# A change to a kernel

A Trainium2 kernel in raw Bass for eight cores. Each change is traced through the code before it is run; then its result is given, and at the end why.

## The inputs

The reference program's inputs, by name, type and shape, before any split over the cores:

~~~text
x: float32 [32, 256, 256]
cond_1024: float32 [32, 256]
L0_cond_router_w: float32 [8, 256]
L0_cond_router_t_w: float32 [8, 256]
L0_cond_router_bias: float32 [8]
L0_cond_sw1: float32 [512, 256]
L0_cond_sw3: float32 [512, 256]
L0_cond_sw2: float32 [256, 512]
L0_cond_rw1: float32 [8, 128, 256]
L0_cond_rw2: float32 [8, 256, 128]
L1_cond_Wx: float32 [256, 256]
L1_cond_Wh: float32 [256, 256]
L1_cond_b: float32 [256]
~~~

## The kernel

This version passes the check below.

~~~python
import math
from contextlib import ExitStack
import concourse.bass as bass
from concourse import mybir
F32 = mybir.dt.float32
F32R = mybir.dt.float32r
F16 = mybir.dt.float16
ALU = mybir.AluOpType
ACT = mybir.ActivationFunctionType
AX = mybir.AxisListType
P = 128
CORES = 8
BATCH, TIME, DIM = 32, 256, 256
SEQS = BATCH // CORES
EXPERTS = 8
HIDDEN_SHARED = 512
KT = DIM // P
STEPS = 64
CHUNKS = TIME // STEPS
TOK = STEPS * SEQS
SHARED = HIDDEN_SHARED // P
BLOCKS = SHARED + EXPERTS
TILES = 2 * SHARED + EXPERTS
EPS = 1e-9
Z_SCALE = 2.0 ** 8
COND = 0
RW = COND + KT * SEQS
RT = RW + KT * EXPERTS
RB = RT + KT * EXPERTS
RANK = RB + EXPERTS
EYE = RANK + EXPERTS
WH = EYE + P
S_COLS = WH + KT * DIM
TILES_OF = TOK // P
ALL_TILES = CHUNKS * TILES_OF
ROUTE_TILES = [(0, TILES_OF), (TILES_OF, 2 * TILES_OF), (2 * TILES_OF, ALL_TILES)]
PASSES = len(ROUTE_TILES)
LATER_TILES = ALL_TILES - TILES_OF
LOGIT_OPS, ROUTER_OPS = 1, [22, 21, 21]
LOGIT_STEPS = range(1, 33, 4)
UP_BANKS = 3
UNITS = ("T0 T1 T2 T3 T4 T5 D0 T6 T7 D1 T8 D2 T9 D3 T10 T11 D4 T12 D5 T13 D6 T14 D7 T15 "
         "D8 D9 D10 D11").split()
UNIT_COLS = KT * P
UNIT_MMS = 6
CHUNK_MMS = len(UNITS) * UNIT_MMS
LOADS = [u.split() for u in ("T0", "T1", "T2 T3", "T4 T5", "T6 T7", "T8 T9", "D0 D1", "T10 T11", "D2 D3", "T12 T13",
                             "T14 T15", "D4 D5", "D6 D7", "D8 D9", "D10 D11")]
PLACES = [u for piece in LOADS for u in piece]
WX = len(PLACES) * UNIT_COLS
W_COLS = WX + KT * DIM
_ends = [0]
for _piece in LOADS:
    _ends.append(_ends[-1] + len(_piece) * UNIT_COLS)
PIECES = list(zip(_ends, _ends[1:])) + [(WX, W_COLS)]
X_AFTER = (5, 7, 11)
def place(unit):
    return PLACES.index(unit) * UNIT_COLS
FIRST_SPLITS = [(place(f"T{i}"), place(f"T{i}") + 2 * UNIT_COLS) for i in (4, 6, 8, 10, 12, 14, 0, 2)]
LATER_SPLITS = ([(place(f"D{b}"), place(f"D{b}") + UNIT_COLS) for b in range(BLOCKS)]
                + [(WX + k * DIM, WX + (k + 1) * DIM) for k in range(KT)])
SPLITS = FIRST_SPLITS + LATER_SPLITS
FIRST_X = 2
WHOLE_T = 4
EARLY_D = 6
GROUP = 16
GROUPS = STEPS // GROUP
ADD_SLOT = 3
TURN_STEP = 1
LOW_ROW = 32
BIAS_MMS = KT
INPUT_MMS = BIAS_MMS * 3 * KT
INPUT_LAG = 3
AHEAD, BEHIND = 2, 4
WARM_UPS = 9
def plan():
    blocks = [[], [-2] * AHEAD + [-1] * BEHIND] + [[] for _ in range(2, CHUNKS)]
    inputs = [[] for _ in range(CHUNKS)]
    idle = []
    c = 1
    for t in range(TIME - 1):
        free = RATE + (t < MORE_STEPS) - (t in LOGIT_STEPS)
        for n in range(1, CHUNKS):
            whole, lagged = len(blocks[n]) == CHUNK_MMS, blocks[n] and blocks[n][-1] + INPUT_LAG <= t
            if whole and len(inputs[n]) < (BIAS_MMS + INPUT_MMS if lagged else BIAS_MMS):
                inputs[n] += [t] * INPUT_RATE
                free -= INPUT_RATE
        for _ in range(free):
            if len(blocks[c]) == CHUNK_MMS and c + 1 < CHUNKS:
                c += 1
            (blocks[c] if len(blocks[c]) < CHUNK_MMS else idle).append(t)
    assert all(inputs[n][-1] <= n * STEPS - 3 for n in range(1, CHUNKS))
    return blocks, inputs, idle
RATE, INPUT_RATE = 3, 2
MORE_STEPS = 8
BLOCK_STEPS, INPUT_STEPS, IDLE_STEPS = plan()
def work_tables(c):
    pe, act, dve = {}, {}, {}
    tile_step = {}
    for mm, t in enumerate(BLOCK_STEPS[c]):
        unit, n = UNITS[mm // UNIT_MMS], mm % UNIT_MMS
        pe.setdefault(t, []).append((unit[0], int(unit[1:]), n))
        if unit[0] == "T" and n == UNIT_MMS - 1:
            tile_step[int(unit[1:])] = t
    made = []
    for b in range(BLOCKS):
        if b < SHARED:
            gate, value = tile_step[2 * b], tile_step[2 * b + 1]
            act.setdefault(gate + 1, []).append(("squash", b))
            dve.setdefault(gate + 2, []).append(("half", b))
            made.append(max(gate + 3, value + 1))
        else:
            tile = tile_step[b + SHARED]
            act.setdefault(tile + 1, []).append(("squash", b))
            dve.setdefault(tile + 2, []).append(("half", b))
            made.append(tile + 3)
        dve.setdefault(made[b], []).append(("product", b))
    for b in range(BLOCKS):
        split = made[b] + (2 if made[b] + 1 in act else 1)
        act.setdefault(split, []).append(("high", b))
        dve.setdefault(split + 1, []).append(("low", b))
    last = BLOCK_STEPS[c][-1]
    for k in range(KT):
        dve.setdefault(last + 1 + k, []).append(("residual", k))
        act.setdefault(last + 2 + k, []).append(("high_x1", k))
        dve.setdefault(last + 3 + k, []).append(("low_x1", k))
    for n, t in enumerate(INPUT_STEPS[c]):
        pe.setdefault(t, []).append(("I", n, 0))
    return pe, act, dve
PE_WORK, ACT_WORK, DVE_WORK = zip(*([{}] * 3 if c == 0 else work_tables(c) for c in range(CHUNKS)))
def later_tables():
    wants = [(("split", len(FIRST_SPLITS) + b), BLOCK_STEPS[1][UNITS.index(f"D{b}") * UNIT_MMS])
             for b in range(EARLY_D, BLOCKS)]
    wants += [(("split", len(FIRST_SPLITS) + BLOCKS + k), INPUT_STEPS[1][BIAS_MMS]) for k in range(KT)]
    wants += [(("part_x", (c - FIRST_X) * KT + k), BLOCK_STEPS[c][0]) for c in range(FIRST_X, CHUNKS) for k in range(KT)]
    act, dve = {}, {}
    t = 0
    for what, by in wants:
        while (any(t in ACT_WORK[c] for c in range(CHUNKS)) or any(t + 1 in DVE_WORK[c] for c in range(CHUNKS))
               or (t + 1) % GROUP == ADD_SLOT):
            t += 1
        assert t + 2 <= by, (what, t, by)
        act[t], dve[t + 1] = what, what
        t += 1
    return act, dve
def routing_steps():
    steps = [LOGIT_STEPS[-1] + 2]
    t = steps[0] + 2
    while len(steps) < ROUTER_OPS[-1]:
        busy = (any(t in DVE_WORK[c] for c in range(CHUNKS)) + (t in DVE_LATER) + (t % GROUP == ADD_SLOT))
        steps += [t] * (2, 1, 0, 0)[busy]
        t += 1
    return steps
FIRST_PE = (
    "T0 T1 time_bias logits0 T2 T3 T4 T5 T6 T7 T8 T9 D0 D1 T10 T11 turn_gates0 D2 T12 T13 spread0 spread1 spread2 "
    "D3 T14 T15 left4 spread3 left5 left6 logits1 left7 left8 left9 left10 left11 right4 right5 right6 "
    "right7 right8 start right9 right10 right11 inputs"
).split()
FIRST_ACT = (
    "x0 squash0 split0 scores0 squash1 split1 squash2 split2 squash3 split3 squash4 split4 squash5 split5 squash6 "
    "squash7 squash8 squash9 bias squash10 wh squash11 wx x1 split6 split7 scores1 split8 split9 split10 split11 split12 split13"
).split()
FIRST_DVE = (
    "low_x0 half0 product0 cond pick time_bias first_route0 low0 first_route1 first_route2 first_route3 "
    "first_route4 half1 first_route5 first_route6 product1 low1 first_route7 first_route8 half2 "
    "first_route9 first_route10 product2 low2 first_route11 first_route12 half3 first_route13 first_route14 "
    "product3 low3 first_route15 first_route16 first_route17 first_route18 first_route19 first_route20 "
    "first_route21 half4 low4 half5 split_gates low5 half6 half7 product4 product5 half8 product6 half9 product7 bias product8 "
    "half10 product9 half11 product10 product11 wh later_route0 later_route1 later_route2 later_route3 later_route4 later_route5 "
    "later_route6 later_route7 residual0 later_route8 later_route9 later_route10 later_route11 later_route12 "
    "later_route13 later_route14 residual1 later_route15 later_route16 later_route17 later_route18 later_route19 "
    "later_route20 low_x1 low6 low7 low8 low9 low10 low11 low12 low13"
).split()
def parted(step):
    what = step.rstrip("0123456789")
    return what, int(step[len(what):] or 0)
ACT_LATER, DVE_LATER = later_tables()
ROUTING_STEPS = routing_steps()
LAST_TURN = ROUTING_STEPS[-1] + 1
def moe_rnn(nc, x_in, w_in, s_in, b_in, scratch, out):
    with ExitStack() as ctx:
        def sb(name, shape, dt=F32):
            return ctx.enter_context(nc.sbuf_tensor(name, shape, dt))
        def pb(name, shape):
            return ctx.enter_context(nc.psum_tensor(name, shape, F32))
        def sem(name):
            return ctx.enter_context(nc.semaphore(name))
        probe = sb("probe", [P, 1])
        w_raw = sb("w_raw", [P, W_COLS])
        w_hi = sb("w_hi", [P, W_COLS], F32R)
        w_lo = sb("w_lo", [P, W_COLS], F32R)
        small = sb("small", [P, S_COLS])
        x = sb("x", [P, CHUNKS, KT, TOK])
        x_hi = sb("x_hi", [P, CHUNKS, KT, TOK], F32R)
        x_lo = sb("x_lo", [P, CHUNKS, KT, TOK], F32R)
        x1 = [sb(f"x1_{p}", [P, KT, TOK]) for p in range(2)]
        x1_hi = sb("x1_hi", [P, KT, TOK], F32R)
        x1_lo = sb("x1_lo", [P, KT, TOK], F32R)
        gate_bc = [sb(f"gate_bc{p}", [P, TOK // P, EXPERTS, P]) for p in range(2)]
        g = [sb(f"g{i}", [P, TOK]) for i in range(BLOCKS)]
        hs_first = sb("hs_first", [P, BLOCKS, TOK])
        u = [sb(f"u{i}", [P, TOK]) for i in range(2)]
        hs = [sb(f"hs{i}", [P, TOK]) for i in range(4)]
        hs_hi = [sb(f"hs_hi{i}", [P, TOK], F32R) for i in range(6)]
        hs_lo = [sb(f"hs_lo{i}", [P, TOK], F32R) for i in range(6)]
        cond_t = sb("cond_t", [P, KT, P])
        cond_s = sb("cond_s", [P, KT * SEQS])
        wh_hi = sb("wh_hi", [P, KT * DIM], F16)
        wh_lo = sb("wh_lo", [P, KT * DIM], F16)
        state_parts = [sb(f"state_parts{i}", [P, KT, 2 * SEQS], F16) for i in range(4)]
        b_raw = sb("b_raw", [LOW_ROW + 1, DIM])
        b_parts = sb("b_parts", [P, DIM], F32R)
        ones = sb("ones", [P, TOK], F32R)
        t_bias = sb("t_bias", [P, EXPERTS])
        comb_t = [None] + [sb(f"comb_t{i}", [(b - a) * EXPERTS, P]) for i, (a, b) in list(enumerate(ROUTE_TILES))[1:]]
        per_token = {n: sb(n, [P, CHUNKS * TOK // P, EXPERTS])
                     for n in ("logit", "score", "sel", "hit", "first", "mask", "comb")}
        per_tile = {n: sb(n, [P, CHUNKS * TOK // P]) for n in ("top", "den")}
        gate_twice = sb("gate_twice", [P, TOK // P, LOW_ROW + EXPERTS])
        gate_parts = sb("gate_parts", [LOW_ROW + EXPERTS, TOK], F32R)
        pick = sb("pick", [LOW_ROW + EXPERTS, EXPERTS], F32R)
        rec = [pb(f"rec{p}", [P, 512]) for p in range(2)]
        spare = [pb(f"spare{i}", [P, 512]) for i in range(2)]
        up = [pb(f"up{i}", [P, 512]) for i in range(UP_BANKS)]
        acc = pb("acc", [P, KT, TOK])
        turned, bias_bank = [spare[1], up[2], rec[1]], rec[0]
        turned_gates = [rec[0], spare[0], rec[1][:, TOK:]]
        first_gates = turned_gates[0]
        first_sums = [acc[:, 0, :], rec[1][:, 0:TOK]]
        h = [bank_[:, :].rearrange("p (m n) -> p m n", m=KT) for bank_ in (spare[1], spare[0])]
        spread = [bank_[:, n * TOK:(n + 1) * TOK] for bank_ in (rec[0], *spare, rec[0])
                  for n in range(2)]
        probe_set = sem("probe_set")
        small_loaded = sem("small_loaded")
        wh_loaded = sem("wh_loaded")
        b_loaded = sem("b_loaded")
        x_loaded = [sem(f"x_loaded{c}") for c in range(CHUNKS)]
        w_loaded = [sem(f"w_loaded{i}") for i in range(len(PIECES))]
        comb_stored = sem("comb_stored")
        picks_made = sem("picks_made")
        picks_cleared = sem("picks_cleared")
        gate_twice_cleared = sem("gate_twice_cleared")
        gate_hi_done = sem("gate_hi_done")
        gate_lo_done = sem("gate_lo_done")
        gate_spread = sem("gate_spread")
        gate_loaded = [sem(f"gate_loaded{c}") for c in range(CHUNKS)]
        out_stored = sem("out_stored")
        w_hi_done = sem("w_hi_done")
        w_lo_done = sem("w_lo_done")
        wx_scaled = sem("wx_scaled")
        x_hi_done = sem("x_hi_done")
        x_lo_done = sem("x_lo_done")
        t_bias_done = sem("t_bias_done")
        t_bias_copied = sem("t_bias_copied")
        logits_done = sem("logits_done")
        score_done = sem("score_done")
        router_step = [sem(f"router_step{i}") for i in range(PASSES)]
        left_done = sem("left_done")
        comb_turned = [sem(f"comb_turned{i}") for i in range(PASSES)]
        comb_copied = sem("comb_copied")
        up_done = sem("up_done")
        act_done = sem("act_done")
        half_done = sem("half_done")
        hs_done = sem("hs_done")
        hs_hi_done = sem("hs_hi_done")
        hs_lo_done = sem("hs_lo_done")
        block_done = sem("block_done")
        x1_done = sem("x1_done")
        x1_hi_done = sem("x1_hi_done")
        x1_lo_done = sem("x1_lo_done")
        input_done = sem("input_done")
        cond_tiled = sem("cond_tiled")
        cond_scaled = sem("cond_scaled")
        wh_hi_done = sem("wh_hi_done")
        wh_lo_done = sem("wh_lo_done")
        b_cleared = sem("b_cleared")
        ones_set = sem("ones_set")
        b_hi_done = sem("b_hi_done")
        b_lo_done = sem("b_lo_done")
        first_high_done = sem("first_high_done")
        z_done = sem("z_done")
        h_hi_done = sem("h_hi_done")
        h_done = sem("h_done")
        h_lo_done = sem("h_lo_done")
        out_done = sem("out_done")
        block = ctx.enter_context(nc.Block())
        def z(t, m=None, steps=1):
            bank, at = rec[(t // STEPS) % 2], (t % STEPS) * SEQS
            if m is not None:
                return bank[:, m * TOK + at:m * TOK + at + steps * SEQS]
            return bank[:, 0:KT * TOK].rearrange("p (m n) -> p m n", m=KT)[:, :, at:at + SEQS]
        def state(t, steps=1):
            at = (t % GROUP) * SEQS
            return h[(t // GROUP) % 2][:, :, at:at + steps * SEQS]
        def high_part(t):
            return state_parts[(t - 1) % 4][:, :, SEQS:2 * SEQS]
        def low_part(t):
            return state_parts[t % 4][:, :, 0:SEQS]
        def up_bank(c, tile):
            return up[(c * TILES + tile) % UP_BANKS][:, 0:TOK]
        def piece_of(col):
            return next(i for i, (a, b) in enumerate(PIECES) if a <= col < b)
        def splits_to(col):
            return next(i for i, (a, b) in enumerate(SPLITS) if a <= col < b) + 1
        def x_parts_to(c, k):
            return c + 1 if c < FIRST_X else FIRST_X + (c - FIRST_X) * KT + k + 1
        @block.sync
        def _(sp):
            def load_x(c):
                sp.dma_start(x[:, c], x_in[c]).then_inc(x_loaded[c], 16)
            def load_w(n):
                a, b = PIECES[n]
                sp.dma_start(w_raw[:, a:b], w_in[a * P:b * P].rearrange("(p n) -> p n", p=P)).then_inc(w_loaded[n], 16)
            load_x(0)
            for n in range(len(PIECES)):
                load_w(n)
                for c, after in enumerate(X_AFTER):
                    if n == after:
                        load_x(c + 1)
            sp.dma_start(small[:, WH:], s_in[:, WH:]).then_inc(wh_loaded, 16)
            sp.wait_ge(b_cleared, 2)
            for row in (0, LOW_ROW):
                sp.dma_start(b_raw[row:row + 1, :], b_in).then_inc(b_loaded, 16)
            def gates_out(i):
                a, b = ((n - TILES_OF) * EXPERTS for n in ROUTE_TILES[i])
                sp.wait_ge(comb_copied, i)
                sp.dma_start(scratch[a:b, :], comb_t[i][:, :]).then_inc(comb_stored, 16)
                sp.wait_ge(comb_stored, 16 * i)
            def gates_in(c):
                rows = scratch[(c - 1) * 2 * EXPERTS:c * 2 * EXPERTS, :].rearrange("(o r) n -> o (r n)", o=1)
                sp.dma_start(gate_bc[c % 2][:, :, :, :].rearrange("p s e n -> p (s e n)"),
                             rows.broadcast_to([P, EXPERTS * TOK])).then_inc(gate_loaded[c], 16)
            def store(c, k, cols):
                sp.dma_start(out[:, c, k, cols], x1[c % 2][:, k, cols]).then_inc(out_stored, 16)
            gates_out(1)
            gates_in(1)
            gates_out(2)
            gates_in(2)
            for c in range(CHUNKS - 1):
                if 1 <= c and c + 2 < CHUNKS:
                    sp.wait_ge(hs_done, (c + 1) * BLOCKS)
                    gates_in(c + 2)
                sp.wait_ge(out_done, (c + 1) * GROUPS)
                for k in range(KT):
                    store(c, k, slice(0, TOK))
            late = TOK - GROUP * SEQS
            sp.wait_ge(out_done, CHUNKS * GROUPS - 1)
            for k in range(KT):
                store(CHUNKS - 1, k, slice(0, late))
            sp.wait_ge(out_done, CHUNKS * GROUPS)
            store(CHUNKS - 1, slice(0, KT), slice(late, TOK))
            sp.wait_ge(out_stored, 16 * (KT * CHUNKS + 1))
        @block.tensor
        def _(pe):
            def mm(dst, w, v, start=False, stop=False):
                return pe.matmul(dst, w, v, start=start, stop=stop, skip_group_check=True)
            def time_bias():
                pe.wait_ge(cond_tiled, 1)
                for k in range(KT):
                    ins = mm(bias_bank[:, 0:EXPERTS], cond_t[:, k, :],
                             small[:, RT + k * EXPERTS:RT + (k + 1) * EXPERTS], k == 0, k == KT - 1)
                ins.then_inc(t_bias_done, 1)
            def logits(c):
                if c == 0:
                    pe.wait_ge(small_loaded, 16)
                if c > 0:
                    pe.wait_ge(x_loaded[c], 16)
                if c == 1:
                    pe.wait_ge(half_done, SHARED + 7)
                for i in range(TILES_OF):
                    for k in range(KT):
                        ins = mm(turned[c][:, i * EXPERTS:(i + 1) * EXPERTS], x[:, c, k, i * P:(i + 1) * P],
                                 small[:, RW + k * EXPERTS:RW + (k + 1) * EXPERTS], i == 0 and k == 0)
                ins.then_inc(logits_done, 1)
            def later_logit(n):
                tile, k = divmod(n, KT)
                c, i = 2 + tile // TILES_OF, tile % TILES_OF
                if tile % TILES_OF == 0 and k == 0:
                    pe.wait_ge(x_loaded[c], 16)
                ins = mm(turned[2][:, tile * EXPERTS:(tile + 1) * EXPERTS], x[:, c, k, i * P:(i + 1) * P],
                         small[:, RW + k * EXPERTS:RW + (k + 1) * EXPERTS], n == 0)
                if n == len(LOGIT_STEPS) - 1:
                    ins.then_inc(logits_done, 1)
            def turn_gates(i):
                pe.wait_ge(router_step[i], ROUTER_OPS[i])
                if i == 0:
                    pe.wait_ge(t_bias_copied, 1)
                    for n in range(TILES_OF):
                        ins = pe.transpose(first_gates[0:LOW_ROW + EXPERTS, n * P:(n + 1) * P], gate_twice[:, n, :],
                                           small[:, EYE:EYE + P])
                else:
                    a, b = ROUTE_TILES[i]
                    if i == 1:
                        pe.wait_ge(hs_done, SHARED + 4)
                    ins = pe.transpose(turned_gates[i][0:(b - a) * EXPERTS, 0:P],
                                       per_token["comb"][:, a:b, :].rearrange("p t e -> p (t e)"),
                                       small[:, EYE:EYE + P])
                ins.then_inc(comb_turned[i], 1)
            def spread_gates(n):
                if n == 0:
                    pe.wait_ge(picks_made, 2)
                    pe.wait_ge(gate_lo_done, 1)
                if n == 3:
                    pe.wait_ge(hs_done, SHARED + 2)
                for e in (2 * n, 2 * n + 1):
                    rows = pick[:, e:e + 1].broadcast_to([LOW_ROW + EXPERTS, P])
                    ins = mm(spread[e], rows, gate_parts[:, :], e % 2 == 0, True)
                ins.then_inc(gate_spread, 1)
            def high_ready(col):
                pe.wait_ge(w_hi_done, splits_to(col))
            def low_ready(col):
                pe.wait_ge(w_lo_done, splits_to(col))
            def up_wait(c, i):
                back, prev = divmod(c * TILES + i - UP_BANKS, TILES)
                if c == 1 and i == 1:
                    pe.wait_ge(router_step[1], LOGIT_OPS)
                if back >= 0:
                    if prev >= 2 * SHARED:
                        pe.wait_ge(half_done, back * BLOCKS + prev - SHARED + 1)
                    elif prev % 2:
                        pe.wait_ge(hs_done, back * BLOCKS + prev // 2 + 1)
                    else:
                        pe.wait_ge(half_done, back * BLOCKS + prev // 2 + 1)
            def up_whole(i):
                up_wait(0, i)
                col = place(f"T{i}")
                pe.wait_ge(w_loaded[piece_of(col)], 16)
                if i == 0:
                    pe.wait_ge(x_loaded[0], 16)
                for k in range(KT):
                    ins = mm(up_bank(0, i), w_raw[:, col + k * P:col + (k + 1) * P], x[:, 0, k, :], k == 0, k == KT - 1)
                ins.then_inc(up_done, 1)
            def up_mm(c, i, n):
                part, k = divmod(n, KT)
                if n == 0:
                    up_wait(c, i)
                col = place(f"T{i}") + k * P
                if i == (WHOLE_T if c == 0 else 0):
                    if part == 0 and (k == 0 or c >= FIRST_X):
                        pe.wait_ge(x_hi_done, x_parts_to(c, k))
                    if part == 1 and (k == 0 or c >= FIRST_X):
                        pe.wait_ge(x_lo_done, x_parts_to(c, k))
                if (c == 0 or c == 1 and i < WHOLE_T) and k == 0:
                    if part == 0:
                        high_ready(col)
                    if part == 2:
                        low_ready(col)
                w = w_lo if part == 2 else w_hi
                v = x_lo if part == 1 else x_hi
                ins = mm(up_bank(c, i), w[:, col:col + P], v[:, c, k, :], n == 0, n == UNIT_MMS - 1)
                if n == UNIT_MMS - 1:
                    ins.then_inc(up_done, 1)
            def down_whole(b, halves):
                pe.wait_ge(hs_done, b + 1)
                col = place(f"D{b}")
                pe.wait_ge(w_loaded[piece_of(col)], 16)
                for m in halves:
                    ins = mm(first_sums[m], w_raw[:, col + m * P:col + (m + 1) * P], hs_first[:, b, :],
                             b == 0, b == BLOCKS - 1)
                    if m == 0 and b == BLOCKS - 1:
                        ins.then_inc(left_done, 1)
                    if m == KT - 1:
                        ins.then_inc(block_done, 1)
            def down_mm(c, b, n):
                part, m = divmod(n, KT)
                col = place(f"D{b}") + m * P
                if n == 0:
                    pe.wait_ge(hs_hi_done, (c - 1) * BLOCKS + b + 1)
                    if b == 0:
                        pe.wait_ge(x1_done, c * KT)
                if c == 1 and part == 0 and m == 0:
                    high_ready(col)
                if c == 1 and part == 1 and m == 0:
                    low_ready(col)
                if part == 2 and m == 0:
                    pe.wait_ge(hs_lo_done, (c - 1) * BLOCKS + b + 1)
                w = w_lo if part == 1 else w_hi
                v = hs_lo[b % 6] if part == 2 else hs_hi[b % 6]
                ins = mm(acc[:, m, :], w[:, col:col + P], v[:, :], b == 0 and n == 0, b == BLOCKS - 1 and part == 2)
                if n == UNIT_MMS - 1:
                    ins.then_inc(block_done, 1)
            def bias_mm(c, m):
                if c == 1 and m == 0:
                    pe.wait_ge(comb_copied, PASSES - 1)
                if c == 0 and m == 0:
                    pe.wait_ge(ones_set, 1)
                    pe.wait_ge(b_lo_done, 1)
                    pe.wait_ge(hs_done, BLOCKS)
                mm(rec[c % 2][:, m * TOK:(m + 1) * TOK], b_parts[:, m * P:(m + 1) * P], ones[:, :], m == 0)
            def input_whole(k):
                if k == 0:
                    pe.wait_ge(wx_scaled, 1)
                pe.wait_ge(x1_done, k + 1)
                for m in range(KT):
                    col = WX + k * DIM + m * P
                    ins = mm(rec[0][:, m * TOK:(m + 1) * TOK], w_raw[:, col:col + P], x1[0][:, k, :])
                if k == KT - 1:
                    ins.then_inc(input_done, 1)
            def input_mm(c, n):
                k, part, m = n // (3 * KT), n // KT % 3, n % KT
                col = WX + k * DIM + m * P
                if part == 0 and m == 0:
                    if c == 1:
                        low_ready(col)
                    pe.wait_ge(x1_hi_done, (c - 1) * KT + k + 1)
                if part == 2 and m == 0:
                    pe.wait_ge(x1_lo_done, (c - 1) * KT + k + 1)
                w = w_lo if part == 1 else w_hi
                v = x1_lo if part == 2 else x1_hi
                ins = mm(rec[c % 2][:, m * TOK:(m + 1) * TOK], w[:, col:col + P], v[:, k, :])
                if n == INPUT_MMS - 1:
                    ins.then_inc(input_done, 1)
            def moe(c, t):
                for what, i, n in PE_WORK[c].get(t, ()):
                    if what == "T":
                        up_mm(c, i, n)
                    if what == "D":
                        down_mm(c, i, n)
                    if what == "I" and i < BIAS_MMS:
                        bias_mm(c, i)
                    elif what == "I":
                        input_mm(c, i - BIAS_MMS)
            def wh(part, k, m):
                return part[:, k * DIM + m * P:k * DIM + (m + 1) * P]
            def start_state():
                pe.wait_ge(wh_loaded, 16)
                pe.wait_ge(cond_scaled, 1)
                for m in range(KT):
                    for k in range(KT):
                        mm(z(0, m), small[:, WH + k * DIM + m * P:WH + k * DIM + (m + 1) * P],
                           cond_s[:, k * SEQS:(k + 1) * SEQS])
            def weights_low(t):
                if t + 2 < TIME:
                    pe.wait_ge(h_hi_done, t + 2)
                else:
                    pe.wait_ge(h_done, t + 1)
                for m in range(KT):
                    for k in range(KT):
                        mm(z(t + 1, m), wh(wh_lo, k, m), high_part(t)[:, k, :])
            def weights_high(t):
                pe.wait_ge(h_lo_done, t + 1)
                if (t + 2) % STEPS:
                    for m in range(KT):
                        for k in range(KT):
                            ins = mm(z(t + 1, m, 2), wh(wh_hi, k, m), state_parts[t % 4][:, k, :])
                else:
                    for m in range(KT):
                        for k in range(KT):
                            ins = mm(z(t + 1, m), wh(wh_hi, k, m), low_part(t)[:, k, :])
                ins.then_inc(z_done, 1)
                if (t + 2) % STEPS == 0 and t + 2 < TIME:
                    first_high(t + 1)
            def first_high(t):
                for m in range(KT):
                    for k in range(KT):
                        ins = mm(z(t + 1, m), wh(wh_hi, k, m), high_part(t)[:, k, :])
                ins.then_inc(first_high_done, 1)
            pe.wait_ge(ones_set, 1)
            for _ in range(WARM_UPS):
                mm(acc[:, :, :], ones[:, 0:P],
                   ones[:, :].rearrange("p (o n) -> p o n", o=1).broadcast_to([P, KT, TOK]), True)
            for what, n in map(parted, FIRST_PE):
                if what == "time_bias":
                    time_bias()
                if what == "logits":
                    logits(n)
                if what == "turn_gates":
                    turn_gates(n)
                if what == "spread":
                    spread_gates(n)
                if what == "T" and n < WHOLE_T:
                    up_whole(n)
                elif what == "T":
                    for mm_ in range(UNIT_MMS):
                        up_mm(0, n, mm_)
                if what == "D":
                    down_whole(n, range(KT))
                if what == "left":
                    down_whole(n, [0])
                if what == "right":
                    down_whole(n, [1])
                if what == "start":
                    for mm_ in range(BIAS_MMS):
                        bias_mm(0, mm_)
                    start_state()
                if what == "inputs":
                    for k in range(KT):
                        input_whole(k)
            moe(1, -2)
            pe.wait_ge(wh_lo_done, 1)
            pe.wait_ge(h_done, 1)
            first_high(0)
            moe(1, -1)
            for t in range(TIME - 1):
                weights_low(t)
                weights_high(t)
                if t == TURN_STEP:
                    turn_gates(1)
                if t == LAST_TURN:
                    turn_gates(2)
                for c in range(1, CHUNKS):
                    moe(c, t)
                if t in LOGIT_STEPS:
                    later_logit(LOGIT_STEPS.index(t))
                for _ in range(IDLE_STEPS.count(t)):
                    mm(up[0][:, 0:TOK], ones[:, 0:P], ones[:, :], True)
        @block.scalar
        def _(act):
            def split(n):
                a, b = SPLITS[n]
                if a < WX:
                    for i in range(piece_of(a), piece_of(b - 1) + 1):
                        act.wait_ge(w_loaded[i], 16)
                else:
                    act.wait_ge(wx_scaled, 1)
                act.copy(w_hi[:, a:b], w_raw[:, a:b]).then_inc(w_hi_done, 1)
            def scale_wx():
                act.wait_ge(w_loaded[len(PIECES) - 1], 16)
                act.activation(w_raw[:, WX:W_COLS], w_raw[:, WX:W_COLS], ACT.Copy, scale=Z_SCALE
                               ).then_inc(wx_scaled, 1)
            def split_wh():
                act.wait_ge(wh_loaded, 16)
                act.activation(wh_hi[:, :], small[:, WH:WH + KT * DIM], ACT.Copy, scale=Z_SCALE).then_inc(wh_hi_done, 1)
            def split_x(c):
                act.wait_ge(x_loaded[c], 16)
                act.copy(x_hi[:, c], x[:, c]).then_inc(x_hi_done, 1)
            def part_x(n):
                c, k = FIRST_X + n // KT, n % KT
                act.wait_ge(x_loaded[c], 16)
                act.copy(x_hi[:, c, k], x[:, c, k]).then_inc(x_hi_done, 1)
            def split_bias():
                act.wait_ge(b_cleared, 2)
                act.wait_ge(b_loaded, 32)
                act.activation(b_parts[0:LOW_ROW + 1, :], b_raw[:, :], ACT.Copy, scale=Z_SCALE).then_inc(b_hi_done, 1)
            def scores(i):
                a, b = ROUTE_TILES[i]
                act.wait_ge(router_step[i], LOGIT_OPS)
                act.activation(per_token["score"][:, a:b, :], per_token["logit"][:, a:b, :], ACT.Sigmoid
                               ).then_inc(score_done, 1)
            def squash(c, b):
                tile = 2 * b if b < SHARED else b + SHARED
                act.wait_ge(up_done, c * TILES + tile + 1)
                if c > 0:
                    act.wait_ge(hs_done, (c - 1) * BLOCKS + b + 1)
                if b < SHARED:
                    ins = act.activation(g[b][:, :], up_bank(c, tile), ACT.Tanh, scale=0.5)
                else:
                    ins = act.activation(g[b][:, :], up_bank(c, tile), ACT.Erf, scale=math.sqrt(0.5))
                ins.then_inc(act_done, 1)
            def high(c, b):
                act.wait_ge(hs_done, c * BLOCKS + b + 1)
                if (c - 1) * BLOCKS + b >= 6:
                    act.wait_ge(block_done, c * BLOCKS + b - 5)
                act.copy(hs_hi[b % 6][:, :], hs[b % 4][:, :]).then_inc(hs_hi_done, 1)
            def high_x1(c, k):
                act.wait_ge(x1_done, c * KT + k + 1)
                if c > 1:
                    act.wait_ge(input_done, c)
                act.copy(x1_hi[:, k, :], x1[c % 2][:, k, :]).then_inc(x1_hi_done, 1)
            def moe(c, t):
                for what, b in ACT_WORK[c].get(t, ()):
                    if what == "squash":
                        squash(c, b)
                    if what == "high":
                        high(c, b)
                    if what == "high_x1":
                        high_x1(c, b)
            def later(t):
                what, n = ACT_LATER.get(t, ("", 0))
                if what == "split":
                    split(n)
                if what == "part_x":
                    part_x(n)
            def state_high(t):
                if t == 1 or t % STEPS == 0 and t > 0:
                    act.wait_ge(first_high_done, t // STEPS + 1)
                act.activation(high_part(t), z(t), ACT.Tanh, scale=1.0 / Z_SCALE).then_inc(h_hi_done, 1)
            def state_full(t):
                if t > 0:
                    act.wait_ge(z_done, t)
                act.activation(state(t), z(t), ACT.Tanh, scale=1.0 / Z_SCALE).then_inc(h_done, 1)
            act.dma_start(small[:, 0:WH], s_in[:, 0:WH]).then_inc(small_loaded, 16)
            act.wait_ge(probe_set, 1)
            act.activation(probe[:, :], probe[:, :], ACT.Sigmoid)
            for what, n in map(parted, FIRST_ACT):
                if what == "x":
                    split_x(n)
                if what == "split":
                    split(n)
                if what == "wx":
                    scale_wx()
                if what == "wh":
                    split_wh()
                if what == "bias":
                    split_bias()
                if what == "scores":
                    scores(n)
                if what == "squash":
                    squash(0, n)
            act.wait_ge(input_done, 1)
            state_high(0)
            state_full(0)
            state_high(1)
            moe(1, -1)
            for t in range(TIME - 1):
                state_full(t + 1)
                if t + 2 < TIME - 1:
                    state_high(t + 2)
                for c in range(1, CHUNKS):
                    moe(c, t)
                later(t)
                if t == ROUTING_STEPS[0] + 1:
                    scores(2)
        @block.gpsimd
        def _(pool):
            pool.memset(probe[:, :], 0.0).then_inc(probe_set, 1)
            pool.memset(ones[:, :].bitcast(F32), 1.0).then_inc(ones_set, 1)
            pool.memset(b_parts[:, :].bitcast(F32), 0.0).then_inc(b_cleared, 1)
            pool.memset(b_raw[:, :], 0.0).then_inc(b_cleared, 1)
            pool.memset(pick[:, :].bitcast(F32), 0.0).then_inc(picks_cleared, 1)
            pool.memset(gate_twice[:, :, :], 0.0).then_inc(gate_twice_cleared, 1)
            pool.wait_ge(small_loaded, 16)
            pool.tensor_copy(cond_t[:, :, :].rearrange("p k (t b) -> p k t b", b=SEQS),
                             small[:, COND:COND + KT * SEQS].rearrange("p (k o b) -> p k o b", k=KT, o=1)
                             .broadcast_to([P, KT, P // SEQS, SEQS])).then_inc(cond_tiled, 1)
        @block.vector
        def _(dve):
            def low_split(n):
                a, b = SPLITS[n]
                dve.wait_ge(w_hi_done, n + 1)
                dve.tensor_tensor(w_lo[:, a:b], w_raw[:, a:b], w_hi[:, a:b].bitcast(F32), ALU.subtract
                                  ).then_inc(w_lo_done, 1)
            def low_part_x(n):
                c, k = FIRST_X + n // KT, n % KT
                dve.wait_ge(x_hi_done, x_parts_to(c, k))
                dve.tensor_tensor(x_lo[:, c, k], x[:, c, k], x_hi[:, c, k].bitcast(F32), ALU.subtract
                                  ).then_inc(x_lo_done, 1)
            def low_wh():
                dve.wait_ge(wh_hi_done, 1)
                dve.scalar_tensor_tensor(out=wh_lo[:, :], in0=small[:, WH:WH + KT * DIM], scalar=Z_SCALE,
                                         in1=wh_hi[:, :], op0=ALU.mult, op1=ALU.subtract).then_inc(wh_lo_done, 1)
            def low_x(c):
                dve.wait_ge(x_hi_done, c + 1)
                dve.tensor_tensor(x_lo[:, c], x[:, c], x_hi[:, c].bitcast(F32), ALU.subtract).then_inc(x_lo_done, 1)
            def each(v):
                p, n = v.shape
                return v.rearrange("p (t o) -> p t o", o=1).broadcast_to([p, n, EXPERTS])
            def per_expert(v, tiles):
                return v.rearrange("p (o e) -> p o e", o=1).broadcast_to([P, tiles, EXPERTS])
            def routing(i, op):
                a, b = ROUTE_TILES[i]
                n, done = b - a, router_step[i]
                logit, score, sel, hit, mask1, mask, comb = (
                    per_token[k][:, a:b, :] for k in ("logit", "score", "sel", "hit", "first", "mask", "comb"))
                top, den = (per_tile[k][:, a:b] for k in ("top", "den"))
                bias, rank, t_bias_all = (per_expert(v, n) for v in (
                    small[:, RB:RB + EXPERTS], small[:, RANK:RANK + EXPERTS], t_bias[:, :]))
                if op == 0:
                    dve.wait_ge(logits_done, i + 1)
                    dve.wait_ge(t_bias_copied, 1)
                elif op == LOGIT_OPS:
                    dve.wait_ge(score_done, i + 1)
                else:
                    dve.wait_ge(done, op)
                if op == 0:
                    raw = turned[i][:, 0:n * EXPERTS].rearrange("p (t e) -> p t e", t=n)
                    ins = dve.tensor_tensor(logit, raw, t_bias_all, ALU.add)
                elif op == 1:
                    ins = dve.tensor_tensor(sel, score, bias, ALU.add)
                elif op in (2, 8):
                    ins = dve.tensor_reduce(top, sel, AX.X, ALU.max)
                elif op in (3, 9):
                    ins = dve.tensor_tensor(hit, sel, each(top), ALU.is_equal)
                elif op in (4, 10):
                    ins = dve.tensor_tensor(hit, hit, rank, ALU.mult)
                elif op in (5, 11):
                    ins = dve.tensor_reduce(top, hit, AX.X, ALU.max)
                elif op in (6, 12):
                    ins = dve.tensor_tensor(mask1 if op == 6 else mask, hit, each(top), ALU.is_equal)
                elif op == 7:
                    ins = dve.scalar_tensor_tensor(out=sel, in0=mask1, scalar=-3.0e38, in1=sel, op0=ALU.mult,
                                                   op1=ALU.add)
                elif op == 13:
                    ins = dve.tensor_tensor(mask, mask1, mask, ALU.add)
                elif op == 14:
                    ins = dve.tensor_tensor(comb, mask, score, ALU.mult)
                elif op == 15:
                    ins = dve.tensor_reduce(den, comb, AX.X, ALU.add)
                elif op == 16:
                    ins = dve.scalar_tensor_tensor(out=mask, in0=each(den), scalar=EPS, in1=mask, op0=ALU.is_le,
                                                   op1=ALU.mult)
                elif op == 17:
                    ins = dve.tensor_scalar(den, den, EPS, None, ALU.add)
                elif op == 18:
                    ins = dve.reciprocal(den, den)
                elif op == 19:
                    ins = dve.tensor_tensor(comb, comb, each(den), ALU.mult)
                else:
                    out = comb
                    if i == 0:
                        if op == 20:
                            dve.wait_ge(gate_twice_cleared, 1)
                        col = 0 if op == 20 else LOW_ROW
                        out = gate_twice[:, :, col:col + EXPERTS]
                    ins = dve.scalar_tensor_tensor(out=out, in0=mask, scalar=0.5, in1=comb, op0=ALU.mult, op1=ALU.max)
                ins.then_inc(done, 1)
            def split_gates():
                dve.wait_ge(comb_turned[0], 1)
                dve.tensor_copy(gate_parts[:, :], first_gates[0:LOW_ROW + EXPERTS, 0:TOK]).then_inc(gate_hi_done, 1)
                dve.wait_ge(gate_hi_done, 1)
                low = slice(LOW_ROW, LOW_ROW + EXPERTS)
                dve.tensor_tensor(gate_parts[low, :], first_gates[low, 0:TOK], gate_parts[low, :].bitcast(F32),
                                  ALU.subtract).then_inc(gate_lo_done, 1)
            def copy_gates(i):
                dve.wait_ge(comb_turned[i], 1)
                a, b = ROUTE_TILES[i]
                dve.tensor_copy(comb_t[i][:, :], turned_gates[i][0:(b - a) * EXPERTS, 0:P]).then_inc(comb_copied, 1)
            def make_picks():
                dve.wait_ge(small_loaded, 16)
                dve.wait_ge(picks_cleared, 1)
                for row in (0, LOW_ROW):
                    rows = slice(row, row + EXPERTS)
                    dve.tensor_copy(pick[rows, :], small[rows, EYE + row:EYE + row + EXPERTS]).then_inc(picks_made, 1)
            def scale_condition():
                dve.wait_ge(small_loaded, 16)
                dve.tensor_scalar(cond_s[:, :], small[:, COND:COND + KT * SEQS], Z_SCALE, None, ALU.mult
                                  ).then_inc(cond_scaled, 1)
            def copy_time_bias():
                dve.wait_ge(t_bias_done, 1)
                dve.tensor_copy(t_bias[:, :], bias_bank[:, 0:EXPERTS]).then_inc(t_bias_copied, 1)
            def low_bias():
                dve.wait_ge(b_hi_done, 1)
                rows = slice(LOW_ROW, LOW_ROW + 1)
                dve.scalar_tensor_tensor(out=b_parts[rows, :], in0=b_raw[rows, :], scalar=Z_SCALE,
                                         in1=b_parts[rows, :].bitcast(F32), op0=ALU.mult, op1=ALU.subtract
                                         ).then_inc(b_lo_done, 1)
            def half(c, b):
                dve.wait_ge(act_done, c * BLOCKS + b + 1)
                if b < SHARED:
                    if b >= 2:
                        dve.wait_ge(hs_done, c * BLOCKS + b - 1)
                    into, tile = u[b % 2], 2 * b
                else:
                    into, tile = g[b], b + SHARED
                dve.scalar_tensor_tensor(out=into[:, :], in0=g[b][:, :], scalar=1.0, in1=up_bank(c, tile),
                                         op0=ALU.add, op1=ALU.mult).then_inc(half_done, 1)
            def product(c, b):
                into = hs_first[:, b, :] if c == 0 else hs[b % 4][:, :]
                if (c - 1) * BLOCKS + b >= 4:
                    dve.wait_ge(hs_lo_done, (c - 1) * BLOCKS + b - 3)
                if b < SHARED:
                    dve.wait_ge(half_done, c * BLOCKS + b + 1)
                    dve.wait_ge(up_done, c * TILES + 2 * b + 2)
                    dve.scalar_tensor_tensor(out=into, in0=u[b % 2][:, :], scalar=0.5,
                                             in1=up_bank(c, 2 * b + 1), op0=ALU.mult, op1=ALU.mult).then_inc(hs_done, 1)
                else:
                    e = b - SHARED
                    if c == 0:
                        dve.wait_ge(gate_spread, e // 2 + 1)
                    elif e == 0:
                        dve.wait_ge(gate_loaded[c], 16)
                    dve.wait_ge(half_done, c * BLOCKS + b + 1)
                    halves = [v.rearrange("p (s n) -> p s n", s=2) for v in (into, g[b][:, :])]
                    gates = spread[e].rearrange("p (s n) -> p s n", s=2) if c == 0 else gate_bc[c % 2][:, :, e, :]
                    dve.scalar_tensor_tensor(out=halves[0], in0=halves[1], scalar=0.5, in1=gates,
                                             op0=ALU.mult, op1=ALU.mult).then_inc(hs_done, 1)
            def low(c, b):
                dve.wait_ge(hs_hi_done, (c - 1) * BLOCKS + b + 1)
                if (c - 1) * BLOCKS + b >= 6:
                    dve.wait_ge(block_done, c * BLOCKS + b - 5)
                dve.tensor_tensor(hs_lo[b % 6][:, :], hs[b % 4][:, :], hs_hi[b % 6][:, :].bitcast(F32), ALU.subtract
                                  ).then_inc(hs_lo_done, 1)
            def residual(c, m):
                if c == 0 and m == 0:
                    dve.wait_ge(left_done, 1)
                elif c == 0 or m == 0:
                    dve.wait_ge(block_done, (c + 1) * BLOCKS)
                    if c >= 2:
                        dve.wait_ge(out_stored, 16 * KT * (c - 1))
                dve.scalar_tensor_tensor(out=x1[c % 2][:, m, :], in0=first_sums[m] if c == 0 else acc[:, m, :],
                                         scalar=1.0 / 3.0, in1=x[:, c, m, :],
                                         op0=ALU.mult, op1=ALU.add).then_inc(x1_done, 1)
            def low_x1(c, k):
                dve.wait_ge(x1_hi_done, (c - 1) * KT + k + 1)
                if c > 1:
                    dve.wait_ge(input_done, c)
                dve.tensor_tensor(x1_lo[:, k, :], x1[c % 2][:, k, :], x1_hi[:, k, :].bitcast(F32), ALU.subtract
                                  ).then_inc(x1_lo_done, 1)
            def moe(c, t):
                for what, b in DVE_WORK[c].get(t, ()):
                    if what == "half":
                        half(c, b)
                    if what == "product":
                        product(c, b)
                    if what == "low":
                        low(c, b)
                    if what == "residual":
                        residual(c, b)
                    if what == "low_x1":
                        low_x1(c, b)
            def later(t):
                what, n = DVE_LATER.get(t, ("", 0))
                if what == "split":
                    low_split(n)
                if what == "part_x":
                    low_part_x(n)
            def add_states(n):
                dve.wait_ge(h_done, (n + 1) * GROUP)
                c, at = n // GROUPS, n % GROUPS * GROUP * SEQS
                tokens = x1[c % 2][:, :, at:at + GROUP * SEQS]
                dve.tensor_tensor(tokens, state(n * GROUP, GROUP), tokens, ALU.add).then_inc(out_done, 1)
            def state_low(t):
                dve.wait_ge(h_done, t + 1)
                dve.tensor_tensor(low_part(t), state(t), high_part(t), ALU.subtract).then_inc(h_lo_done, 1)
            for what, n in map(parted, FIRST_DVE):
                if what == "pick":
                    make_picks()
                if what == "cond":
                    scale_condition()
                if what == "time_bias":
                    copy_time_bias()
                if what == "bias":
                    low_bias()
                if what == "wh":
                    low_wh()
                if what == "low_x":
                    low_x(n)
                if what == "low":
                    low_split(n)
                if what in ("first_route", "later_route"):
                    routing(0 if what == "first_route" else 1, n)
                if what == "split_gates":
                    split_gates()
                if what == "half":
                    half(0, n)
                if what == "product":
                    product(0, n)
                if what == "residual":
                    residual(0, n)
            state_low(0)
            for t in range(TIME - 1):
                if t + 1 < TIME - 1:
                    state_low(t + 1)
                for n in range(1, CHUNKS):
                    moe(n, t)
                later(t)
                for op in range(ROUTER_OPS[2]):
                    if ROUTING_STEPS[op] == t:
                        routing(2, op)
                if t == TURN_STEP + 1:
                    copy_gates(1)
                if t == LAST_TURN + 1:
                    copy_gates(2)
                if t >= GROUP and t % GROUP == ADD_SLOT:
                    add_states(t // GROUP - 1)
            add_states(TIME // GROUP - 1)
def kernel(x, cond_1024, L0_cond_router_w, L0_cond_router_t_w, L0_cond_router_bias, L0_cond_sw1,
           L0_cond_sw3, L0_cond_sw2, L0_cond_rw1, L0_cond_rw2, L1_cond_Wx, L1_cond_Wh, L1_cond_b):
    import numpy as np
    import concourse.bacc as bacc
    from concourse.bass_utils import run_bass_kernel_spmd
    def rows(a):
        a = np.asarray(a).reshape(KT, P, -1)
        return a.transpose(1, 0, 2).reshape(P, -1)
    def cols(a):
        return rows(np.asarray(a).T)
    x_np = np.asarray(x).reshape(CORES, SEQS, CHUNKS, STEPS, KT, P).transpose(0, 2, 5, 4, 3, 1)
    x_np = np.ascontiguousarray(x_np).reshape(CORES, CHUNKS, P, KT, TOK)
    w1, w3, wx = cols(L0_cond_sw1), cols(L0_cond_sw3), rows(L1_cond_Wx)
    sw2, rw1, rw2 = np.asarray(L0_cond_sw2), np.asarray(L0_cond_rw1), np.asarray(L0_cond_rw2)
    def unit(name):
        i = int(name[1:])
        if name[0] == "T" and i < 2 * SHARED:
            return (w3 if i % 2 else w1).reshape(P, KT, SHARED, P)[:, :, i // 2].reshape(P, UNIT_COLS)
        if name[0] == "T":
            return rw1[i - 2 * SHARED].reshape(P, KT, P).transpose(2, 1, 0).reshape(P, UNIT_COLS)
        if i < SHARED:
            return sw2[:, i * P:(i + 1) * P].T
        return rw2[i - SHARED].T
    w_np = np.concatenate([np.concatenate([unit(name) for name in piece], axis=1).reshape(-1) for piece in LOADS]
                          + [wx.reshape(-1)])
    bias = np.broadcast_to(np.asarray(L0_cond_router_bias)[None, :], (P, EXPERTS))
    rank = np.broadcast_to(np.arange(EXPERTS, 0, -1, dtype=np.float32)[None, :], (P, EXPERTS))
    eye = np.eye(P, dtype=np.float32)
    b_np = np.asarray(L1_cond_b).reshape(1, DIM)
    maps = []
    for n in range(CORES):
        cond = np.asarray(cond_1024)[n * SEQS:(n + 1) * SEQS]
        s_np = np.concatenate([cols(cond), cols(L0_cond_router_w), cols(L0_cond_router_t_w), bias, rank, eye,
                               rows(L1_cond_Wh)], axis=1)
        maps.append({"x_in": x_np[n], "w_in": w_np, "s_in": np.ascontiguousarray(s_np), "b_in": b_np})
    nc = bacc.Bacc("TRN2", target_bir_lowering=False, num_devices=CORES)
    ins = [nc.dram_tensor(n, a.shape, F32, kind="ExternalInput").ap() for n, a in maps[0].items()]
    scratch = nc.dram_tensor("scratch", (LATER_TILES * EXPERTS, P), F32, kind="Internal").ap()
    out = nc.dram_tensor("out", (P, CHUNKS, KT, TOK), F32, kind="ExternalOutput").ap()
    moe_rnn(nc, *ins, scratch, out)
    results = run_bass_kernel_spmd(nc, maps, core_ids=list(range(CORES))).results
    got = np.stack([np.asarray(r["out"]) for r in results])
    got = got.reshape(CORES, P, CHUNKS, KT, STEPS, SEQS).transpose(0, 5, 2, 4, 3, 1)
    return np.ascontiguousarray(got).reshape(BATCH, TIME, DIM)
~~~

## The check

Each version is built for the chip and then run in the instruction-level simulator with its race detector on. The run must end, and the outputs must be finite and agree with the reference within bounds. A version can fail by a data race, a semaphore race, a deadlock, NaN or inf, wrong values, a read of memory that it has not written, or a refusal by the build. The simulator fills memory that was never written with NaN and refuses most reads of bytes that still belong to an earlier tile.

## Change 1, to the kernel above

~~~diff
--- before.py
+++ after.py
@@ -62,7 +62,7 @@
 SPLITS = FIRST_SPLITS + LATER_SPLITS
 FIRST_X = 2
 WHOLE_T = 4
-EARLY_D = 6
+EARLY_D = 3
 GROUP = 16
 GROUPS = STEPS // GROUP
 ADD_SLOT = 3
@@ -158,7 +158,7 @@
 ).split()
 FIRST_ACT = (
     "x0 squash0 split0 scores0 squash1 split1 squash2 split2 squash3 split3 squash4 split4 squash5 split5 squash6 "
-    "squash7 squash8 squash9 bias squash10 wh squash11 wx x1 split6 split7 scores1 split8 split9 split10 split11 split12 split13"
+    "squash7 squash8 squash9 bias squash10 wh squash11 wx x1 split6 split7 scores1 split8 split9 split10"
 ).split()
 FIRST_DVE = (
     "low_x0 half0 product0 cond pick time_bias first_route0 low0 first_route1 first_route2 first_route3 "
@@ -167,9 +167,9 @@
     "product3 low3 first_route15 first_route16 first_route17 first_route18 first_route19 first_route20 "
     "first_route21 half4 low4 half5 split_gates low5 half6 half7 product4 product5 half8 product6 half9 product7 bias product8 "
     "half10 product9 half11 product10 product11 wh later_route0 later_route1 later_route2 later_route3 later_route4 later_route5 "
-    "later_route6 later_route7 residual0 later_route8 later_route9 later_route10 later_route11 later_route12 "
-    "later_route13 later_route14 residual1 later_route15 later_route16 later_route17 later_route18 later_route19 "
-    "later_route20 low_x1 low6 low7 low8 low9 low10 low11 low12 low13"
+    "later_route6 later_route7 residual0 low_x1 later_route8 later_route9 later_route10 later_route11 later_route12 "
+    "later_route13 later_route14 later_route15 later_route16 later_route17 later_route18 later_route19 later_route20 low6 "
+    "residual1 low7 low8 low9 low10"
 ).split()
 def parted(step):
     what = step.rstrip("0123456789")
~~~

### Trace

1. Hunks in order.
 - `EARLY_D = 3` (was 6): moves splits D3, D4, D5 out of the prologue and into the `wants` of `later_tables`, so it changes `ACT_LATER`, `DVE_LATER` and whatever derives from them, `ROUTING_STEPS` and `LAST_TURN`.
 - `FIRST_ACT` loses `split11 split12 split13`.
 - `FIRST_DVE` loses `low11 low12 low13`, moves `low_x1` up to after `residual0`, and moves `residual1` down to between `low6` and `low7`.

2. Are the split counts still in order? The prologue does splits 0..10 (8 of `FIRST_SPLITS` plus D0, D1, D2). Later entries begin at `len(FIRST_SPLITS) + 3` = 11, so `w_hi_done` reaches n+1 exactly when split n completes. No split is skipped or doubled.

3. Prologue order. `low_x1` waits `x_hi_done` 2, which ACT gives at `x1`, after `wx` and before `split6`; nothing there waits for later DVE work. `residual1` sits behind `low6`, which needs `w_hi_done` 7 from `split6`, also ahead of `scores1`. `scores1` needs `later_route0`, already issued. `residual1` waits `block_done` 12 from PE's `right11`, which needs none of these. PE's `inputs` then gets `x1_done` 2. No cycle here.

4. Block timetable for chunk 1. Six matmuls are placed at -2 and -1, then `free` is 3, plus 1 for t<8, minus 1 at t=1,5,...,29. Through t=53 the total is 6 + 54*3 + 8 - 8 = 168 = `CHUNK_MMS`. So the last block matmul is at 53, and at t=54 `whole` is true: `INPUT_STEPS[1]` begins with 54, 54, the two `bias_mm(1, m)`.

5. ACT and DVE work of chunk 1. Tile ends T0..T15: -1,1,3,4,6,7,12,14,18,23,27,29,33,37,41,45. This gives:
 - ACT: 0,3,4,7,8,10,13,16,19,22,24,27,28,30,31,33,34,37,38,41,42,45,46,49,55,56.
 - DVE: 1,2,4,5,6,8,9,11,14,15,17,20,21,23,25,26,28-32,34,35,36,38,39,40,42,43,44,46,47,48,50,54-57.

 Free t (not ACT, t+1 not DVE, (t+1)%16 not 3): 6,9,11,12,15,17,21,23,26,32,36,40,44,48,51,52.

6. Does the assert in `later_tables` hold? There are now 15 wants: D3..D11 at 6,9,11,12,15,17,21,23,26; WX at 32,36; `part_x` at 40,44,48,51. The first uses: D3 matmul 78 at t=23, D4 at 30, D5 at 34, D11 at 52; WX at 56; chunk 2 at 54. Every t+2 is within its `by` (44+2 <= 54), so the assert passes. `DVE_LATER` now also holds 45, 49, 52; with 12 wants it stopped at 41.

7. `routing_steps` is the derived place. Start is 31, then t=33 on. Step 33 (later): 1 op; 34: 1; 35 is work plus `ADD_SLOT`: 0; 36..50: each is busy once, 15 ops, where 45 and 49 used to be empty and take 2. Total after 50 is 1+2+15 = 18. Step 51 (`ADD_SLOT`): 19; 52 (later): 20; 53 is empty: two entries, length 22. The extra entry is unused, as only `range(ROUTER_OPS[2])` is read. `ROUTING_STEPS[-1]` = 53 and `LAST_TURN` = 54. With the old table it ended at 51, so `LAST_TURN` was 52 and the copy came at DVE step 53.

8. Does the later turn still fit before chunk 1's bias matmuls? `turn_gates(2)` writes `rec[1][:, TOK:]`, and `bias_mm(1, 0)` guards that bank with `pe.wait_ge(comb_copied, PASSES - 1)`, that is 2. At PE step 54 the order is `weights_low(54)`, `weights_high(54)` (`z_done` = 55), `turn_gates(2)`, then `moe(1, 54)` with that wait. `turn_gates(2)` itself gets through: op 20 runs at DVE step 53, giving `router_step[2]` 21.

9. Who raises `comb_copied` to 2? Only `copy_gates(2)`, at `if t == LAST_TURN + 1`, DVE step 55. The DVE queue is strict FIFO (the Trainium skill's PSUM page), so everything before it in step 55 must start first. Step 55 opens with `state_low(56)`, which waits `h_done` 57. That increment is `state_full(56)` on ACT, behind `act.wait_ge(z_done, 56)`. The 56th `z_done` comes from `weights_high(55)`, which PE issues after `bias_mm(1, 0)` of step 54.

10. The ring: PE `bias_mm(1, 0)` waits for `copy_gates(2)`; DVE is stopped at `state_low(56)`; ACT is stopped at `state_full(56)`; ACT waits for PE's next step. No other increment of these semaphores exists. In the old table the copy at DVE step 53 needed only `h_done` 55 from `weights_high(53)`, ahead of the bias, so it closed.

11. The remaining places: moved low splits still precede their `low_ready` uses, since DVE 7 for D3 comes well before t=23. No operand or buffer changes.

12. Weighing: nothing racy precedes the ring, and the ring does not depend on timing. The forecast is that the kernel stops at recurrence step 54 of PE, on every schedule, as a deadlock.

Verdict before the run: it deadlocks (chance of passing: 3 in 100).

### Result

The version deadlocked.

~~~text
DeadlockException: Deadlock detected!
simulate(): machine quiescent with 31 timeline(s) still parked — deadlock:
  core 0 I-1164: parked on SemWait { wait: SyncWait { sync_type: semaphore, id: 152, ant_name: Some("comb_copied"), wait_mode: sem_ge_imm, wait_value: Some(2), wait_reg: None }, receive_overhead_ns: 29 }
  core 0 I-4219: parked on SemWait { wait: SyncWait { sync_type: semaphore, id: 173, ant_name: Some("z_done"), wait_mode: sem_ge_imm, wait_value: Some(56), wait_reg: None }, receive_overhead_ns: 8 }
[cut]
~~~

## Trying a fix

Steps 7 to 10 hold. I-1164, parked on `comb_copied` 2, is `bias_mm(1, 0)` in step 54; I-4219, parked on `z_done` 56, is `state_full(56)`. `copy_gates(2)` must run before `state_low(56)`; moving it to DVE step 54 keeps `EARLY_D = 3`.

~~~diff
--- before.py
+++ after.py
@@ -950,5 +950,5 @@
                 if t == TURN_STEP + 1:
                     copy_gates(1)
-                if t == LAST_TURN + 1:
+                if t == LAST_TURN:
                     copy_gates(2)
                 if t >= GROUP and t % GROUP == ADD_SLOT:
~~~

DVE step 54 opens with `state_low(55)`, fed by `weights_high(54)`, and `residual(1, 0)` needs blocks finished by step 53. Both precede the bias wait, as does `turn_gates(2)`, whose operands are ready from DVE step 53. The copy can therefore finish and release PE. Buffers and counts stay the same, and `comb_turned[2]` still guards the read. The remaining risk is a fault in later chunks or in the moved prologue entries that the deadlock hid; none was found in the code. Chance of passing: 91 in 100.

The patched version passed the check.

The run confirms that the ring is gone and no later fault shows; the patched version was not run on a chip. The patch cures it, giving up the spare step between turn and copy. Untried: `LAST_TURN` without its `+ 1`. "Steps 7 to 10 hold" is too wide: `LAST_TURN` reads the extra entry, and `copy_gates(1)` also raises `comb_copied`. "I-1164 … is `bias_mm(1, 0)`" is likely: `gates_out(2)` awaits the same value.

## Why change 1 failed

The deciding rule comes from the code: the copy must come no later than Vector step 54, whose `state_low(55)` needs only `weights_high(54)`, issued before the bias. Before the change the copy at step 53 met this. On a chip the failing version's waits would block (not run); the Trainium skill's page on debugging hangs lists unsatisfiable semaphore waits as a cause.

The trace in hindsight. The forecast was right. Steps 7 to 9 decided it. Recounted, the tile ends, free steps, 15 placements, 22 routing entries and both semaphore values agree with the code and the message. Two sentences are false. Step 7's "The extra entry is unused" overlooks that `LAST_TURN` reads `ROUTING_STEPS[-1]`, which is that entry; it is 53 like the one before it, so no number changes. The other is step 10's "No other increment of these semaphores exists". `copy_gates(1)` also raises `comb_copied`, to 1 in Vector step 2, and earlier `weights_high` calls bring `z_done` to 55; neither reaches the awaited values. The first result settles that the prologue reordering in step 3 did not stop the run before this ring; the patched version, which keeps that reordering and `EARLY_D = 3`, passed.

To carry over. When a change adds work to one table from which another schedule is derived, recompute the derived last step and compare it with the in-order wait of the engine that consumes its result; here one recurrence step too late closed a cycle.
